# A change to a kernel

A Trainium2 kernel in raw Bass. Each change is traced through the code before it is run; then its result is given, and at the end why.

## The inputs

The reference program's inputs, by name, type and shape:

~~~text
x: float32 [8, 256, 256]
ctx_1024: float32 [8, 120, 256]
g_xattn: float32 [1]
g_ffn: float32 [1]
L0_xattn_w_q: float32 [256, 1024]
L0_xattn_w_kv: float32 [256, 2048]
L0_xattn_w_out: float32 [1024, 256]
L0_xattn_b_out: float32 [256]
L0_ffn_W1: float32 [8, 1024, 256]
L0_ffn_W2: float32 [8, 256, 1024]
L0_ffn_Wr: float32 [8, 256]
~~~

## The kernel

This version passes the check below. Parts that the changes do not touch are left out, as marked.

~~~python
from contextlib import ExitStack
import numpy as np
import concourse.bass as bass
from concourse import mybir
ALU = mybir.AluOpType
ACT = mybir.ActivationFunctionType
AX = mybir.AxisListType
F32 = mybir.dt.float32
F16 = mybir.dt.float16
BF16 = mybir.dt.bfloat16
I32 = mybir.dt.int32
U32 = mybir.dt.uint32
P = 128
B, N, D = 8, 256, 256
# ... lines 15 to 17 left out
E, DFF = 8, 1024
# ... lines 19 to 48 left out
PRODUCT_ORDER = (("Awq", 4), ("Q3", 2), ("X2T", -1), ("Q1", 2), ("LG", -1), ("FE", -2), ("Ka", 2), ("Vb", 1), ("OT0a", 0),
                 ("MT1", 1), ("OT1b", 0), ("Kb", 2), ("A3", 2), ("OT0b", 0), ("Q2", 2), ("RK", -1), ("PJ1", 0),
                 ("FL", -30), ("XT", 3), ("PJ0", 0), ("Actx", 3), ("MT0", 2), ("Awk", 3), ("AM", 2), ("OT1a", 1),
                 ("Va", 2), ("Q0", 3),)
FULL_ORDER = (("Awq", 4), ("Q3", 2), ("X2T", -1), ("Q1", 2), ("LG", -1), ("FE", -2), ("Ka", 2), ("Vb", 1), ("OT0a", 0),
              ("MT1", 1), ("OT1b", 0), ("Kb", 2), ("A3", 2), ("OT0b", 0), ("Q2", 2), ("RK", -1), ("FL", -30),
              ("PJ1", 0), ("XT", 3), ("PJ0", 0), ("Actx", 3), ("MT0", 2), ("Awk", 3), ("AM", 2), ("OT1a", 1), ("Va", 2),
              ("Q0", 3),)
HIGH_ORDER = (("Q3", 1), ("Q1", 1), ("Ka", 1), ("Vb", 0), ("OT0a", -1), ("OT1b", -1), ("OT0b", -1), ("Kb", 1),
              ("Q2", 1), ("XT", 2), ("OT1a", 0), ("Va", 1), ("Q0", 2),)
FREE_ORDER = (("OT0b", -1), ("RK", -2), ("Q2", 1), ("PJ1", -1), ("XT", 2), ("PJ0", -1), ("Awk", 2), ("MT0", 1),
              ("AM", 1), ("OT1a", 0), ("Awq", 3), ("Va", 1), ("Q0", 2), ("Q3", 2), ("X2T", -1), ("Actx", 3), ("Q1", 2),
# ... lines 61 to 78 left out
        self.before = {}
# ... lines 80 to 114 left out
def build(nc, x, ctxT, wq, wkv, wo, bo, gx, gf, w1, w2, wr, out, xn2_dram, table, w1_dram):
    ctx = ExitStack()
    with ctx:
# ... lines 118 to 437 left out
        def _(pool):
# ... lines 439 to 504 left out
            def p_low(b, u, h):
                if not 0 <= b < B:
                    return
                g = UNITS * b + u
                pool.wait_ge(exp_done[h], g + 1)
                pool.tensor_tensor(pT[g % 2][:, 1, h, :], pT32[:, h, :], pT[g % 2][:, 0, h, :],
                                   ALU.subtract).then_inc(pT_low[h], 1)
            def residual(b, t):
                if not 0 <= b < B:
                    return
                pool.wait_ge(xres_in[t], 16 * (b + 1))
                if b == 0:
                    pool.wait_ge(tanh_done, 2)
                pool.tensor_tensor(xres[t][:], xres[t][:], bout[:], ALU.add).then_inc(xb_done[t], 1)
            def scatter(b, t):
# ... lines 520 to 528 left out
            def norm2_factors(b):
# ... lines 530 to 544 left out
            def split_low(q, i, k):
# ... lines 546 to 571 left out
            def find_rows(b, late):
# ... lines 573 to 589 left out
                    for i in range(NT):
                        pool.wait_ge(xn2_out[i], 16 * ((B if t else EARLY_B) + 1))
                if t >= XG:
                    pool.wait_ge(xs_full, t - XG + 1)
                pool.indirect_dma_start(out=xg[t % XG][:], out_offset=None, in_=xn2_dram[0:rows],
                                        in_offset=bass.IndirectOffsetOnAxis(row_of[:, t:t + 1], 0)).then_inc(xg_in[t % XG], 16)
            def add(t):
                rows = EARLY_B * N if t < EARLY else T + P
                if t in (0, EARLY):
                    for i in range(NT):
                        pool.wait_ge(x2_out[i], 16 * ((B if t else EARLY_B) + i))
                most = 16 * ((t + 1) // 2)
                if t in (1, 2):
                    pool.wait_ge(y_added[1 - t % 2], most)
                elif t:
                    if t in (3, EARLY):
                        pool.wait_ge(turns_done, 1 + (t == EARLY))
                    turn = pool.value_load(add_wait[0:1, t:t + 1], min_val=most - 16, max_val=most)
                    pool.wait_ge(y_added[1 - t % 2], turn)
                    pool.tensor_tensor(turn_over[:, t:t + 1], row_id[:], row_id[:], ALU.mult)
                if t >= 2:
                    pool.wait_ge(y_added[t % 2], 16 * (t // 2))
                pool.wait_ge(y_done, t + 1)
                pool.indirect_dma_start(out=out[0:rows], out_offset=bass.IndirectOffsetOnAxis(row_of[:, t:t + 1], 0),
                                        in_=yt[t % XG][:], in_offset=None, compute_op=ALU.add).then_inc(y_added[t % 2], 16)
            def tile_gather(b, t):
                if b == B - 1:
                    gather(t)
# ... lines 618 to 673 stand in the diff
                add(t)
        @block.scalar
        def _(act):
            act.dma_start(tg[:, 0:1], gx.unsqueeze(0).to_broadcast((P, 1))).then_inc(small_in, 16)
            act.dma_start(tg[:, 1:2], gf.unsqueeze(0).to_broadcast((P, 1))).then_inc(small_in, 16)
            act.dma_start(bout[:], bo.unsqueeze(0).to_broadcast((P, D))).then_inc(small_in, 16)
            act.dma_start(wrs[:], wr).then_inc(small_in, 16)
            def tanh_gates(b):
                if b == 0:
                    act.wait_ge(small_in, 64)
                    nc.scalar.activation(tg[:], tg[:], ACT.Tanh).then_inc(tanh_done, 1)
            def load_silu(b):
                if b == B - 1:
                    nc.scalar.activation(amax[:, 0:1], logit_scale[:], ACT.Silu)
            def weight_high(b, i, j):
                if b:
                    return
                lo, hi = PIECES[i][j]
                act.wait_ge(up_done[min(i, 3)], 1 if i < 3 else i - 2)
                nc.scalar.activation(half(i, 0, lo, hi), RAWS[i][:, :, lo:hi], ACT.Copy,
                                     scale=up[:, i:i + 1]).then_inc(w_high[i][j], 1)
            def bank_full(name, b):
                act.wait_ge(job_full, JOBS.fulled(name, b))
                return j_bank[JOBS.bank(name, b)]
            def x_high(b):
                if not 0 < b < B:
                    return
                if b > 1:
# ... lines 702 to 705 left out
            def k_high(b, i):
                if not 0 <= b < B:
                    return
                if b >= 2:
                    act.wait_ge(st_full, UNITS * (b - 2) + 2 * i + 2)
                src = bank_full("K" + "ab"[i], b)
                nc.scalar.activation(kT[b % 2][:, 0, 4 * i:4 * i + 4, :], src[:, 0:4 * M].rearrange("p (c m) -> p c m", m=M),
                                     ACT.Copy, scale=DOWN_KV).then_inc(job_high, 1)
            def v_high(b, i):
                if not 0 <= b < B:
                    return
                if b >= 2:
                    act.wait_ge(av_full, 2 * (UNITS * (b - 2) + 2 * i + 2))
                src = bank_full("V" + "ab"[i], b)
                nc.scalar.activation(v[b % 2][:, 0, 8 * i:8 * i + 8, 0:DH], src[0:M, :].rearrange("p (h d) -> p h d", d=DH),
                                     ACT.Copy, scale=DOWN_KV).then_inc(job_high, 1)
            def q_high(b, q):
                if not 0 <= b < B:
                    return
                if b >= 2:
                    act.wait_ge(st_full, UNITS * (b - 2) + 2 * (q // 2) + 2)
                src = bank_full(f"Q{q}", b)
                nc.scalar.activation(qT[b % 2][:, 0, 2 * q:2 * q + 2, :], src[:].rearrange("p (c n) -> p c n", c=2),
                                     ACT.Copy, scale=DOWN_Q).then_inc(job_high, 1)
            def o_high(b, t, i):
                if not 0 <= b < B:
                    return
                if b:
                    act.wait_ge(job_full, JOBS.fulled(f"PJ{t}", b - 1))
                src = bank_full(f"OT{t}" + "ab"[i], b)
                nc.scalar.activation(oT[t][:, 0, 4 * i:4 * i + 4, :], src[:].rearrange("p (c n) -> p c n", c=4),
                                     ACT.Copy).then_inc(job_high, 1)
            def exps(b, u, h):
# ... lines 739 to 752 left out
            def gate_ratio(b):
# ... lines 754 to 772 left out
            def norm2(b):
# ... lines 774 to 782 left out
            def weight_sum(q, i):
                if not 0 <= q < E:
                    return
                act.wait_ge(stage_in[i], 16 * (q + 1))
                if q or i:
                    act.wait_ge(amc_done, 2 * q + i)
                nc.scalar.activation(w2_part(E - 1, 1, 0, 2048), stage[i][:], ACT.Abs,
                                     accum_out=amc[:, 2 * q + i:2 * q + i + 1]).then_inc(amc_done, 1)
# ... lines 791 to 802 left out
            def weight_diagonals(q):
# ... lines 804 to 813 left out
            def split_high(q, i, k):
# ... lines 815 to 846 left out
                nc.scalar.activation(xsT[par][:, 0].rearrange("p k n -> p (k n)"), s_bank[par][:, 0:D],
                                     ACT.Copy, scale=UP_X).then_inc(xs_high, 1)
            def later(sem, t, a):
                count = t * 2 + a + 1 if isinstance(t, int) else act.to_reg(t * 2 + a + 1)
                act.wait_ge(tables_done, 1 if isinstance(t, int) and t < EARLY else 2)
                act.wait_ge(sem, count)
            def hidden(t, a, par):
                early = isinstance(t, int) and t < 2
                free = None if early else t * 2 + a - 3 if isinstance(t, int) else act.to_reg(t * 2 + a - 3)
                later(z_full, t, a)
                if not early:
                    act.wait_ge(h_low, free)
                elif t == 0 and a == 0:
                    act.wait_ge(st_full, UNITS * (B - 1))
                    act.wait_ge(max_full, 4 * (B - 1))
                    act.wait_ge(av_full, 2 * UNITS * (B - 1))
                cols = slice(512 * a, 512 * a + 512)
                nc.scalar.activation(hf[par][:, cols], z_bank[a][:], ACT.Silu,
                                     scale=z_scale[:, bass.ds(t, 1)]).then_inc(silu_done, 1)
                used = None if early else t - 1 if isinstance(t, int) else act.to_reg(t - 1)
                later(silu_done, t, a)
                if not early:
                    act.wait_ge(y_full, used)
                nc.scalar.activation(hT[par][:, 0, 4 * a:4 * a + 4, :], hf[par][:, cols].rearrange("p (c n) -> p c n", c=4),
                                     ACT.Copy, scale=h_scale[:, bass.ds(t, 1)]).then_inc(h_high, 1)
            def tile_high(b, t):
                if b == B - 1:
                    xs_part(t, t % 2)
# ... lines 875 to 890 stand in the diff
                split_high(p, 1, 0)
                k_high(p + 1, 0)
                v_high(p, 1)
                weight_high(p, 3, 1)
                o_high(p - 1, 0, 0)
                exps(p, 1, 0)
# ... lines 897 to 956 stand in the diff
                for a in range(2):
                    hidden(t, a, par)
            run_tiles(act, step)
        @block.vector
        def _(dve):
            chain = Chain(dve, dve_chain)
            for i in range(2):
                for h in range(2):
                    nc.vector.memset(v[i][:, h, :, DH:DH + 1], 1.0 - h).then_inc(zero_done, 1)
            for i in range(2):
                nc.vector.memset(nmp[i][:], 0.0).then_inc(zero_done, 1)
            nc.vector.memset(exp_bias[:], LN_UP_P).then_inc(zero_done, 1)
            nc.vector.memset(x2[1][:], 0.0).then_inc(spare_zero, 1)
            def constants(b):
                if b:
                    return
                dve.wait_ge(ident_done, IDENT)
                nc.vector.tensor_copy(identb[:], ident[:]).then_inc(zero_done, 1)
                for i in range(2):
                    chain.link(nc.vector.memset(entry[i][:], 0.0))
                chain.link(nc.vector.tensor_copy(base[0][:], seg[:]))
            def x_stats(b, part):
                if b:
                    return
                if part == 0:
                    dve.wait_ge(xin_in, 16)
                    src, t0, n, done = xin, 0, NT, stats0_done
# ... lines 984 to 1085 left out
            def v_low(b, i):
                if not 0 <= b < B:
                    return
                src = bank_high("V" + "ab"[i], b)
                low(v[b % 2][:, 1, 8 * i:8 * i + 8, 0:DH], src[0:M, :].rearrange("p (h d) -> p h d", d=DH),
                    v[b % 2][:, 0, 8 * i:8 * i + 8, 0:DH], DOWN_KV, job_free)
            def q_low(b, q):
                if not 0 <= b < B:
                    return
                src = bank_high(f"Q{q}", b)
                low(qT[b % 2][:, 1, 2 * q:2 * q + 2, :], src[:].rearrange("p (c n) -> p c n", c=2),
                    qT[b % 2][:, 0, 2 * q:2 * q + 2, :], DOWN_Q, job_free)
            def o_low(b, t, i):
                if not 0 <= b < B:
                    return
                src = bank_high(f"OT{t}" + "ab"[i], b)
                low(oT[t][:, 1, 4 * i:4 * i + 4, :], src[:].rearrange("p (c n) -> p c n", c=4), oT[t][:, 0, 4 * i:4 * i + 4, :],
                    1.0, job_free)
            def max_rows(b, hf):
                if not 0 <= b < B:
                    return
                if b:
                    dve.wait_ge(st_full, UNITS * (b - 1) + 2 * hf + 2)
                src = bank_full(f"MT{hf}", b)
                nc.vector.tensor_copy(mT[:, hf, :], src[:, 0:N]).then_inc(job_free, 1)
            def add_residual(b, t):
# ... lines 1112 to 1125 left out
            def norm2_rows(b):
                if not 0 <= b < B:
                    return
                if b:
                    dve.wait_ge(job_full, JOBS.fulled("LG", b - 1))
                src = bank_full("X2T", b)
                nc.vector.tensor_copy(xn2T[:].rearrange("p t k n -> p (t k n)"), src[:]).then_inc(job_free, 1)
            def weight_scales(q):
                if not 0 <= q < E:
                    return
                power, up2, src = pw12[:, :, q], upw[q % 2][:], bank_full("AM", q)
                nc.vector.tensor_reduce(power, src[:, 0:2 * (P + 1)].rearrange("p (i n) -> p i n", i=2), AX.X, ALU.max).then_inc(job_free, 1)
                dve.wait_ge(job_free, JOBS.freed("AM", q))
                chain.link(nc.vector.tensor_scalar(power.bitcast(U32), power.bitcast(U32), EXPONENT, None, ALU.bitwise_and))
                nc.vector.tensor_scalar(up2.bitcast(I32), power.bitcast(I32), -1.0, UP_W_OVER, ALU.mult, ALU.add).then_inc(upw_done, 1)
            def slots(b):
                if not 0 <= b < B:
                    return
                src = bank_full("RK", b)
                chain.link(nc.vector.tensor_tensor(slot_e[:], src[:, 0:2 * E].rearrange("p (t e) -> p t e", t=NT),
                                                   base[b % 2][:].unsqueeze(1).to_broadcast([P, NT, E]), ALU.add))
                nc.vector.tensor_tensor(base[1 - b % 2][:], src[:, 2 * E:3 * E], base[b % 2][:], ALU.add).then_inc(job_free, 1)
            def choose(b):
# ... lines 1149 to 1169 left out
            def route(b):
# ... lines 1171 to 1177 left out
                with nc.allow_low_precision(reason="slots are whole numbers below 2^24"):
# ... lines 1179 to 1185 left out
            def split_low(q, i, k):
# ... lines 1187 to 1194 left out
            def row_max(b, c):
# ... lines 1196 to 1213 left out
            def norm_o(b, u, t):
# ... lines 1215 to 1228 left out
            def count_tiles(b, late, stage):
                if b != (EARLY_B, B)[late] - 1:
                    return
                (count_of_each, count_before, place_tiles)[stage](b, late)
# ... lines 1233 to 1262 left out
            def tile_experts(b, late):
# ... lines 1264 to 1271 left out
            def add_turns(b, late):
# ... lines 1273 to 1289 left out
            def tile_scales(b, late, stage):
                if b != B - 1:
                    return
                (expert_scales, up_scales, down_scales)[stage](late)
# ... lines 1294 to 1313 left out
            def row_ids(b, late):
                if b != (EARLY_B, B)[late] - 1:
                    return
                src, c = bank_full(FOUND[late], b), part(late)
                nc.vector.tensor_copy(row_of[:, c], src[:, 0:c.stop - c.start]).then_inc(rows_done, 1)
                nc.vector.tensor_copy(gate_y[:, c], src[:, 64:64 + c.stop - c.start]).then_inc(job_free, 1)
            def tile_gates(b, late):
                if b != B - 1:
                    return
                c = part(late)
                dve.wait_ge(job_free, JOBS.freed(FOUND[late], (EARLY_B, B)[late] - 1))
                nc.vector.tensor_tensor(gate_y[:, c], gate_y[:, c], y_scale[:, c], ALU.mult).then_inc(tables_done, 1)
            def xs_rest(t, par):
                dve.wait_ge(xs_high, t + 1)
                nc.vector.scalar_tensor_tensor(out=xsT[par][:, 1].rearrange("p k n -> p (k n)"), in0=s_bank[par][:, 0:D],
                                               scalar=UP_X, in1=xsT[par][:, 0].rearrange("p k n -> p (k n)"), op0=ALU.mult,
                                               op1=ALU.subtract).then_inc(xs_low, 1)
            def h_split(t, a, par):
                dve.wait_ge(h_high, t * 2 + a + 1)
                nc.vector.scalar_tensor_tensor(out=hT[par][:, 1, 4 * a:4 * a + 4, :],
                                               in0=hf[par][:, 512 * a:512 * a + 512].rearrange("p (c n) -> p c n", c=4),
                                               scalar=h_scale[:, bass.ds(t, 1)], in1=hT[par][:, 0, 4 * a:4 * a + 4, :],
                                               op0=ALU.mult, op1=ALU.subtract).then_inc(h_low, 1)
            def y_gated(t, buf):
                dve.wait_ge(y_full, t + 1)
                if t >= XG:
                    dve.wait_ge(y_added[t % 2], 16 * ((t - XG) // 2 + 1))
                nc.vector.tensor_scalar(yt[buf][:], y_place(t), gate_y[:, bass.ds(t, 1)], None,
                                        ALU.mult).then_inc(y_done, 1)
            def tile_low(b, t):
                if b == B - 1:
                    xs_rest(t, t % 2)
            def tile_h_low(b, t, a):
                if b == B - 1:
                    h_split(t, a, t % 2)
# ... lines 1349 to 1476 stand in the diff
                for a in range(2):
                    h_split(t, a, par)
                y_gated(t - 1, (TILES - 2) % XG if last else (buf - 2) % XG)
            run_tiles(dve, step)
            y_gated(TILES - 1, (TILES - 1) % XG)
        @block.tensor
        def _(pe):
            pe.wait_ge(ident_done, IDENT)
            def three(out, lhs, rhs):
                n = len(lhs)
                for i in range(n):
                    for a, c in ((0, 0), (0, 1), (1, 0)):
                        ins = pe.matmul(out, lhs[i](a), rhs[i](c), start=(i == 0 and a + c == 0),
                                        stop=(i == n - 1 and a == 1))
                return ins
            def plain(out, lhs, rhs):
                for i in range(len(lhs)):
                    ins = pe.matmul(out, lhs[i], rhs[i], start=(i == 0), stop=(i == len(lhs) - 1))
                return ins
            def bank_free(name, b):
                if (name, b) in JOBS.before:
                    pe.wait_ge(job_free, JOBS.freed(*JOBS.before[name, b]))
                return j_bank[JOBS.bank(name, b)]
            def filler(n):
                for _ in range(n):
                    pe.matmul(o_bank[:, 0:P], onesb[:], onesb[:], start=True, stop=True)
            def spare(name, b, n):
                if b != B - 1:
                    return
                dst = bank_free(name, b)
                for _ in range(n):
                    pe.matmul(dst[:, 0:P], onesb[:], onesb[:], start=True, stop=True)
# ... lines 1509 to 1538 left out
            def v_product(b, i):
# ... lines 1540 to 1573 left out
            def o_T(b, t, i):
# ... lines 1575 to 1582 left out
            def max_T(b, hf):
                if not 0 <= b < B:
                    return
                dst = bank_free(f"MT{hf}", b)
                pe.wait_ge(max_read, 4 * b + 2 * hf + 2)
                for t in range(NT):
                    ins = pe.matmul(dst[:, t * P:(t + 1) * P], nmp[hf][:, t, :], identb[:], start=True, stop=True)
                ins.then_inc(job_full, 1)
# ... lines 1591 to 1606 left out
            def out_product(b, t, i):
# ... lines 1608 to 1621 left out
            def norm2_T(b):
# ... lines 1623 to 1631 left out
            def logits(b):
# ... lines 1633 to 1642 left out
            def ranks(b):
# ... lines 1644 to 1653 left out
            def row_scores(b, n):
# ... lines 1655 to 1672 left out
            def col_scores(b, u):
# ... lines 1674 to 1694 left out
            def values(b, u, t):
# ... lines 1696 to 1711 left out
            def find_T(b, late):
# ... lines 1713 to 1739 left out
                        pe.wait_ge(exp_done[h], UNITS * B)
                for q in range(4):
                    c = (4 * a + q) * P
                    ins = three(z_bank[a][:, q * P:(q + 1) * P],
                                [lambda p, kc=kc: w1_tile[buf][:, p, kc, c:c + P] for kc in range(KC)],
                                [lambda p, kc=kc: xsT[par][:, p, kc, :] for kc in range(KC)])
                ins.then_inc(z_full, 1)
            def down_product(e, t, par):
                pe.wait_ge(h_low, t * 2 + 2)
                if t == LISTED + 1:
                    pe.wait_ge(job_free, JOBS.n_free)
                if t:
                    pe.wait_ge(y_done, t - 1 if t > LISTED else t)
                ins = three(y_place(t), [lambda a, fc=fc: hT[par][:, a, fc, :] for fc in range(FC)],
                            [lambda a, fc=fc: w2s[:, bass.ds(e, 1), a, fc, :].rearrange("p e d -> p (e d)") for fc in range(FC)])
                ins.then_inc(y_full, 1)
            def tile_T(b, t):
                if b == B - 1:
                    rows_T(t, t % 2, t % XG, t // XG)
            def tile_up(b, t, a):
                if b == B - 1:
                    up_half(t, a, t % 2, t % XG, t // XG)
            def tile_down(b, t):
                if b != B - 1:
                    return
                if t == 0:
                    pe.wait_ge(experts_done, 1)
                    pe.wait_ge(norm_done, 2 * UNITS * B)
# ... lines 1768 to 1861 stand in the diff
                e_before = expert(t - 1) if t == LISTED else last_expert[0]
                last_expert[0] = expert(t)
                if not last:
                    rows_T(t + 1, 1 - par, buf, before)
                for a in range(2):
                    up_half(t, a, par, t % XG, t // XG)
                down_product(e_before, t - 1, 1 - par)
            run_tiles(pe, step)
            down_product(last_expert[0], TILES - 1, (TILES - 1) % 2)
INPUTS = ("x", "ctxT", "wq", "wkv", "wo", "bo", "gx", "gf", "w1", "w2", "wr")
def kernel(x, ctx_1024, g_xattn, g_ffn, L0_xattn_w_q, L0_xattn_w_kv, L0_xattn_w_out, L0_xattn_b_out, L0_ffn_W1, L0_ffn_W2,
           L0_ffn_Wr):
    import concourse.bacc as bacc
    from concourse.bass_utils import run_bass_kernel_spmd
    def rows(a, k):
        return np.asarray(a).reshape(k, P, -1).transpose(1, 0, 2)
    layout = {
        "x": np.asarray(x).reshape(T, D),
        "ctxT": np.asarray(ctx_1024).reshape(B * M, KC, P).transpose(2, 1, 0),
        "wq": rows(L0_xattn_w_q, KC),
        "wkv": rows(L0_xattn_w_kv, KC),
        "wo": rows(L0_xattn_w_out, IC),
        "bo": np.asarray(L0_xattn_b_out),
        "gx": np.asarray(g_xattn),
        "gf": np.asarray(g_ffn),
        "w1": np.asarray(L0_ffn_W1).reshape(E, DFF, KC, P).transpose(0, 3, 2, 1),
        "w2": np.asarray(L0_ffn_W2).reshape(E, D, FC, P).transpose(0, 3, 2, 1),
        "wr": np.asarray(L0_ffn_Wr).reshape(E, KC, P).transpose(2, 1, 0),
# ... lines 1890 to 1900 left out
~~~

## The check

Each version is built for the chip and then run in the instruction-level simulator with its race detector on. The run must end, and the outputs must be finite and agree with the reference within bounds. A version can fail by a data race, a semaphore race, a deadlock, NaN or inf, wrong values, a read of memory that it has not written, or a refusal by the build. The simulator fills memory that was never written with NaN and refuses most reads of bytes that still belong to an earlier tile.

## Change 1, to the kernel above

~~~diff
--- before.py
+++ after.py
@@ -618,56 +618,83 @@
             def tile_add(b, t):
                 if b == B - 1:
                     add(t)
-            for p in range(-8, B + 3):
+            for p in range(-8, 0):
                 p_low(p + 6, 2, 1)
                 scatter(p + 4, 1)
                 norm2_factors(p + 5)
                 p_low(p + 6, 3, 0)
-                tile_add(p + 4, 2)
                 p_low(p + 6, 3, 1)
-                find_rows(p + 4, 0)
                 split_low(p + 7, 0, 1)
-                tile_gather(p + 6, 2)
                 split_low(p + 7, 0, 3)
                 norm_factors(p + 8, 0)
                 p_low(p + 7, 0, 0)
-                tile_add(p + 1, 4)
-                find_rows(p + 4, 1)
-                tile_gather(p + 6, 3)
-                tile_add(p + 4, 3)
-                tile_add(p + 1, 5)
                 p_low(p + 7, 0, 1)
-                tile_gather(p + 7, 0)
-                tile_gather(p + 7, 1)
-                tile_gather(p + 4, 9)
-                tile_add(p + 5, 0)
                 constants(p + 8)
                 split_low(p + 7 if p else E, 1, 2)
-                tile_add(p, 7)
                 split_low(p + 7 if p else E, 1, 3)
                 p_low(p + 7, 1, 0)
-                tile_gather(p + 6, 4)
                 p_low(p + 7, 1, 1)
-                tile_gather(p + 1, 12)
-                tile_add(p + 1, 6)
-                tile_gather(p + 1, 13)
-                tile_add(p - 3, 8)
                 norm_factors(p + 8, 1)
-                tile_gather(p + 5, 6)
-                tile_gather(p + 5, 7)
-                tile_gather(p + 4, 10)
                 weight_low(p + 8, 0, 0)
                 residual(p + 6, 1)
-                tile_gather(p + 6, 5)
-                tile_add(p + 5, 1)
                 residual(p + 6, 0)
                 norm_factors(p + 7, 2)
                 p_low(p + 7, 2, 0)
-                split_low(E - 1 if p == 0 else E, 1, 2)
-                split_low(E - 1 if p == 0 else E, 1, 3)
-                tile_gather(p + 5, 8)
                 scatter(p + 5, 0)
-                tile_gather(p + 2, 11)
+            p_low(6, 2, 1)
+            scatter(4, 1)
+            norm2_factors(5)
+            p_low(6, 3, 0)
+            p_low(6, 3, 1)
+            find_rows(4, 0)
+            split_low(7, 0, 1)
+            split_low(7, 0, 3)
+            p_low(7, 0, 0)
+            p_low(7, 0, 1)
+            tile_gather(7, 0)
+            tile_gather(7, 1)
+            p_low(7, 1, 0)
+            p_low(7, 1, 1)
+            residual(6, 1)
+            residual(6, 0)
+            p_low(7, 2, 0)
+            split_low(7, 1, 2)
+            split_low(7, 1, 3)
+            scatter(5, 0)
+            p_low(7, 2, 1)
+            scatter(5, 1)
+            norm2_factors(6)
+            p_low(7, 3, 0)
+            p_low(7, 3, 1)
+            tile_gather(7, 2)
+            tile_gather(7, 3)
+            tile_gather(7, 4)
+            residual(7, 1)
+            tile_gather(7, 5)
+            residual(7, 0)
+            scatter(6, 0)
+            scatter(6, 1)
+            norm2_factors(7)
+            tile_add(7, 0)
+            tile_gather(7, 6)
+            tile_gather(7, 7)
+            tile_add(7, 1)
+            tile_gather(7, 8)
+            scatter(7, 0)
+            scatter(7, 1)
+            tile_add(7, 2)
+            find_rows(7, 1)
+            tile_add(7, 3)
+            tile_gather(7, 9)
+            tile_gather(7, 10)
+            tile_gather(7, 11)
+            tile_add(7, 4)
+            tile_add(7, 5)
+            tile_gather(7, 12)
+            tile_add(7, 6)
+            tile_gather(7, 13)
+            tile_add(7, 7)
+            tile_add(7, 8)
             for t in range(LISTED - 1, TILES):
                 if t + XG + 1 < TILES:
                     gather(t + XG + 1)
@@ -875,16 +902,12 @@
             def tile_hidden(b, t, a):
                 if b == B - 1:
                     hidden(t, a, t % 2)
-            for p in range(-2, B + 21):
-                tile_hidden(p - 1, 0, 0)
+            for p in range(-2, 6):
                 norm2(p - 2)
-                tile_hidden(p - 14, 8, 0)
                 split_high(p, 1, 1)
                 weight_high(p + 1, 1, 0)
-                tile_hidden(p - 2, 2, 1)
                 q_high(p + 1, 3)
                 weight_max(p + 1, 3)
-                tile_hidden(p - 1, 0, 1)
                 exps(p, 0, 0)
                 q_high(p + 1, 1)
                 exps(p, 0, 1)
@@ -897,60 +920,116 @@
                 o_high(p - 1, 1, 1)
                 norm_x(p + 2)
                 exps(p, 1, 1)
-                tile_hidden(p - 21, 9, 1)
                 weight_high(p + 1, 1, 1)
-                tile_high(p - 8, 6)
                 weight_high(p + 1, 2, 0)
                 o_high(p - 1, 0, 1)
-                tile_high(p - 2, 4)
-                tile_hidden(p - 8, 4, 1)
                 k_high(p + 1, 1)
                 gate_ratio(p - 2)
-                tile_high(p - 21, 10)
                 weight_high(p, 4, 0)
                 weight_high(p, 4, 1)
-                tile_high(p - 1, 2)
-                tile_hidden(p - 13, 7, 1)
                 tanh_gates(p - 1)
                 q_high(p + 1, 2)
                 exps(p, 2, 0)
                 exps(p, 2, 1)
                 weight_sum(p + 1, 0)
                 x_high(p + 2)
-                tile_hidden(p - 8, 5, 0)
-                tile_hidden(p - 3, 3, 0)
                 weight_sum(p + 1, 1)
                 weight_diagonals(p + 1)
                 exps(p, 3, 0)
-                tile_hidden(p - 1, 1, 0)
                 weight_high(p + 1, 3, 0)
-                tile_hidden(p - 1, 1, 1)
                 weight_max(p + 2, 1)
-                tile_high(p, 0)
-                tile_hidden(p - 10, 6, 1)
                 exps(p, 3, 1)
-                tile_high(p - 13, 9)
-                tile_hidden(p - 10, 7, 0)
                 weight_high(p + 2, 0, 0)
                 weight_high(p + 2, 2, 1)
                 split_high(p + 1, 0, 0)
-                tile_high(p, 1)
-                tile_high(p - 1, 3)
-                tile_hidden(p - 19, 8, 1)
-                load_silu(p)
                 o_high(p, 1, 0)
                 v_high(p + 1, 0)
-                tile_hidden(p - 20, 9, 0)
-                tile_hidden(p - 1, 2, 0)
                 split_high(p + 1, 0, 1)
-                tile_hidden(p - 6, 3, 1)
-                tile_high(p - 5, 5)
                 q_high(p + 2, 0)
-                tile_hidden(p - 8, 5, 1)
-                tile_high(p - 9, 8)
-                tile_high(p - 8, 7)
-                tile_hidden(p - 8, 6, 0)
-                tile_hidden(p - 7, 4, 0)
+            norm2(4)
+            split_high(6, 1, 1)
+            q_high(7, 3)
+            exps(6, 0, 0)
+            q_high(7, 1)
+            exps(6, 0, 1)
+            split_high(6, 1, 0)
+            k_high(7, 0)
+            v_high(6, 1)
+            o_high(5, 0, 0)
+            exps(6, 1, 0)
+            o_high(5, 1, 1)
+            exps(6, 1, 1)
+            o_high(5, 0, 1)
+            k_high(7, 1)
+            gate_ratio(4)
+            q_high(7, 2)
+            exps(6, 2, 0)
+            exps(6, 2, 1)
+            weight_sum(7, 0)
+            weight_sum(7, 1)
+            weight_diagonals(7)
+            exps(6, 3, 0)
+            exps(6, 3, 1)
+            split_high(7, 0, 0)
+            o_high(6, 1, 0)
+            v_high(7, 0)
+            split_high(7, 0, 1)
+            norm2(5)
+            split_high(7, 1, 1)
+            exps(7, 0, 0)
+            exps(7, 0, 1)
+            split_high(7, 1, 0)
+            v_high(7, 1)
+            o_high(6, 0, 0)
+            exps(7, 1, 0)
+            o_high(6, 1, 1)
+            exps(7, 1, 1)
+            o_high(6, 0, 1)
+            gate_ratio(5)
+            exps(7, 2, 0)
+            exps(7, 2, 1)
+            exps(7, 3, 0)
+            tile_high(7, 0)
+            exps(7, 3, 1)
+            tile_high(7, 1)
+            load_silu(7)
+            o_high(7, 1, 0)
+            tile_hidden(7, 0, 0)
+            norm2(6)
+            tile_hidden(7, 0, 1)
+            o_high(7, 0, 0)
+            o_high(7, 1, 1)
+            o_high(7, 0, 1)
+            gate_ratio(6)
+            tile_high(7, 2)
+            tile_hidden(7, 1, 0)
+            tile_hidden(7, 1, 1)
+            tile_high(7, 3)
+            tile_hidden(7, 2, 0)
+            norm2(7)
+            tile_hidden(7, 2, 1)
+            tile_high(7, 4)
+            gate_ratio(7)
+            tile_hidden(7, 3, 0)
+            tile_high(7, 5)
+            tile_hidden(7, 3, 1)
+            tile_hidden(7, 4, 0)
+            tile_high(7, 6)
+            tile_hidden(7, 4, 1)
+            tile_hidden(7, 5, 0)
+            tile_hidden(7, 5, 1)
+            tile_high(7, 7)
+            tile_hidden(7, 6, 0)
+            tile_high(7, 8)
+            tile_hidden(7, 6, 1)
+            tile_hidden(7, 7, 0)
+            tile_hidden(7, 7, 1)
+            tile_high(7, 9)
+            tile_hidden(7, 8, 0)
+            tile_hidden(7, 8, 1)
+            tile_hidden(7, 9, 0)
+            tile_hidden(7, 9, 1)
+            tile_high(7, 10)
             def step(t, par, buf, before, last):
                 if not last:
                     xs_part(t + 1, 1 - par)
@@ -1349,128 +1428,184 @@
             def tile_gated(b, t):
                 if b == B - 1:
                     y_gated(t, t % XG)
-            for p in range(-3, B + 25):
+            for p in range(-3, 6):
                 x_stats(p + 3, 0)
-                tile_scales(p, 0, 0)
                 first_context(p + 1, 1)
-                tile_h_low(p - 6, 3, 0)
                 o_low(p - 1, 0, 1)
-                tile_low(p - 7, 6)
                 slots(p - 2)
                 out_scale(p - 1)
-                tile_scales(p, 0, 1)
-                tile_low(p - 3, 5)
                 route(p - 2)
-                tile_h_low(p - 24, 9, 0)
                 q_low(p + 1, 2)
-                tile_experts(p - 8, 1)
                 norm_o(p, 1, 0)
-                tile_h_low(p - 1, 0, 1)
                 weight_max(p + 3, 2)
                 row_max(p + 1, 1)
-                tile_scales(p, 0, 2)
                 add_residual(p - 1, 1)
-                tile_scales(p - 21, 1, 0)
-                tile_h_low(p - 22, 8, 0)
                 x_low(p + 2)
-                tile_low(p - 21, 8)
-                tile_gates(p, 0)
                 add_residual(p - 1, 0)
-                tile_low(p - 1, 2)
-                count_tiles(p - 7, 1, 2)
-                tile_h_low(p - 1, 1, 0)
-                tile_h_low(p - 1, 1, 1)
-                tile_h_low(p - 6, 3, 1)
                 weight_low(p + 1, 2, 0)
-                tile_h_low(p - 7, 5, 0)
-                count_tiles(p - 2, 0, 0)
                 attn_scales(p + 2, 1)
-                tile_h_low(p - 9, 6, 0)
                 norm_o(p, 1, 1)
                 weight_low(p, 3, 0)
-                count_tiles(p - 2, 0, 1)
-                count_tiles(p - 2, 0, 2)
                 first_context(p + 2, 0)
                 max_rows(p + 1, 0)
                 weight_low(p, 4, 0)
                 x_stats(p + 2, 1)
                 weight_max(p + 3, 0)
                 weight_scales(p + 1)
-                tile_scales(p - 21, 1, 1)
                 weight_low(p + 1, 1, 0)
                 weight_low(p + 1, 2, 1)
-                count_tiles(p - 6, 1, 0)
-                count_tiles(p - 6, 1, 1)
-                tile_low(p, 0)
                 score_scale(p + 2)
                 norm_o(p, 2, 0)
                 row_max(p + 1, 2)
-                tile_low(p, 1)
                 norm_o(p, 2, 1)
                 weight_low(p, 4, 1)
-                tile_gated(p - 3, 2)
                 split_low(p + 1, 0, 0)
                 o_low(p, 1, 0)
-                tile_gated(p - 24, 8)
-                tile_gated(p - 1, 0)
                 attn_scales(p + 3, 2)
                 v_low(p + 1, 0)
-                tile_h_low(p, 0, 0)
                 norm_o(p, 3, 0)
                 q_low(p + 2, 0)
-                tile_low(p - 1, 3)
-                tile_h_low(p - 1, 2, 0)
                 split_low(p + 1, 0, 2)
-                tile_gated(p - 23, 7)
                 q_low(p + 2, 3)
                 weight_max(p + 2, 4)
-                tile_low(p - 21, 9)
                 x_stats(p + 1, 2)
                 norm2_rows(p - 1)
-                tile_low(p - 9, 7)
-                tile_h_low(p - 21, 7, 0)
                 weight_low(p, 3, 1)
-                tile_gated(p - 21, 6)
                 attn_scales(p + 3, 0)
                 norm_o(p, 3, 1)
-                tile_gated(p - 1, 1)
                 q_low(p + 2, 1)
-                tile_h_low(p - 11, 6, 1)
-                tile_h_low(p - 6, 4, 0)
                 choose(p - 1)
                 row_max(p + 1, 3)
-                row_ids(p - 2, 0)
-                tile_experts(p - 2, 0)
                 k_low(p + 2, 0)
-                tile_h_low(p - 6, 4, 1)
                 v_low(p + 1, 1)
                 o_low(p, 0, 0)
-                tile_h_low(p - 22, 8, 1)
-                row_ids(p - 22, 1)
                 constants(p + 3)
                 norm_o(p + 1, 0, 0)
                 split_low(p + 1, 1, 1)
-                tile_h_low(p - 1, 2, 1)
-                tile_h_low(p - 21, 7, 1)
-                tile_h_low(p - 24, 9, 1)
-                tile_h_low(p - 7, 5, 1)
-                tile_gates(p - 23, 1)
-                add_turns(p - 24, 1)
-                tile_low(p - 25, 10)
                 o_low(p, 1, 1)
                 attn_scales(p + 2, 3)
                 max_rows(p + 1, 1)
                 split_low(p + 1, 1, 0)
                 row_max(p + 2, 0)
                 norm_o(p + 1, 0, 1)
-                tile_gated(p - 7, 4)
-                tile_low(p - 1, 4)
-                add_turns(p - 1, 0)
                 weight_low(p + 2, 1, 1)
                 k_low(p + 2, 1)
-                tile_gated(p - 6, 3)
-                tile_scales(p - 22, 1, 2)
-                tile_gated(p - 10, 5)
+            o_low(5, 0, 1)
+            slots(4)
+            route(4)
+            q_low(7, 2)
+            norm_o(6, 1, 0)
+            row_max(7, 1)
+            add_residual(5, 1)
+            add_residual(5, 0)
+            count_tiles(4, 0, 0)
+            norm_o(6, 1, 1)
+            count_tiles(4, 0, 1)
+            count_tiles(4, 0, 2)
+            max_rows(7, 0)
+            weight_scales(7)
+            norm_o(6, 2, 0)
+            row_max(7, 2)
+            norm_o(6, 2, 1)
+            split_low(7, 0, 0)
+            o_low(6, 1, 0)
+            v_low(7, 0)
+            norm_o(6, 3, 0)
+            split_low(7, 0, 2)
+            norm2_rows(5)
+            norm_o(6, 3, 1)
+            choose(5)
+            row_max(7, 3)
+            row_ids(4, 0)
+            tile_experts(4, 0)
+            v_low(7, 1)
+            o_low(6, 0, 0)
+            norm_o(7, 0, 0)
+            split_low(7, 1, 1)
+            o_low(6, 1, 1)
+            max_rows(7, 1)
+            split_low(7, 1, 0)
+            norm_o(7, 0, 1)
+            tile_scales(7, 0, 0)
+            o_low(6, 0, 1)
+            slots(5)
+            tile_scales(7, 0, 1)
+            route(5)
+            norm_o(7, 1, 0)
+            tile_scales(7, 0, 2)
+            add_residual(6, 1)
+            tile_gates(7, 0)
+            add_residual(6, 0)
+            norm_o(7, 1, 1)
+            tile_low(7, 0)
+            norm_o(7, 2, 0)
+            tile_low(7, 1)
+            norm_o(7, 2, 1)
+            o_low(7, 1, 0)
+            tile_h_low(7, 0, 0)
+            norm_o(7, 3, 0)
+            norm2_rows(6)
+            norm_o(7, 3, 1)
+            choose(6)
+            o_low(7, 0, 0)
+            o_low(7, 1, 1)
+            o_low(7, 0, 1)
+            slots(6)
+            route(6)
+            tile_h_low(7, 0, 1)
+            add_residual(7, 1)
+            add_residual(7, 0)
+            tile_low(7, 2)
+            tile_h_low(7, 1, 0)
+            tile_h_low(7, 1, 1)
+            tile_gated(7, 0)
+            tile_low(7, 3)
+            tile_h_low(7, 2, 0)
+            norm2_rows(7)
+            tile_gated(7, 1)
+            choose(7)
+            tile_h_low(7, 2, 1)
+            tile_low(7, 4)
+            add_turns(7, 0)
+            slots(7)
+            route(7)
+            tile_low(7, 5)
+            tile_gated(7, 2)
+            tile_h_low(7, 3, 0)
+            tile_h_low(7, 3, 1)
+            count_tiles(7, 1, 0)
+            count_tiles(7, 1, 1)
+            tile_h_low(7, 4, 0)
+            tile_h_low(7, 4, 1)
+            tile_gated(7, 3)
+            tile_low(7, 6)
+            count_tiles(7, 1, 2)
+            tile_h_low(7, 5, 0)
+            tile_h_low(7, 5, 1)
+            tile_gated(7, 4)
+            tile_experts(7, 1)
+            tile_h_low(7, 6, 0)
+            tile_low(7, 7)
+            tile_gated(7, 5)
+            tile_h_low(7, 6, 1)
+            tile_scales(7, 1, 0)
+            tile_low(7, 8)
+            tile_scales(7, 1, 1)
+            tile_low(7, 9)
+            tile_h_low(7, 7, 0)
+            tile_gated(7, 6)
+            tile_h_low(7, 7, 1)
+            tile_h_low(7, 8, 0)
+            tile_h_low(7, 8, 1)
+            row_ids(7, 1)
+            tile_scales(7, 1, 2)
+            tile_gated(7, 7)
+            tile_gates(7, 1)
+            tile_h_low(7, 9, 0)
+            tile_gated(7, 8)
+            tile_h_low(7, 9, 1)
+            add_turns(7, 1)
+            tile_low(7, 10)
             def step(t, par, buf, before, last):
                 if not last:
                     xs_rest(t + 1, 1 - par)
@@ -1768,94 +1903,134 @@
                     for k in range(4):
                         pe.wait_ge(w2_low[k], E)
                 down_product(expert(t), t, t % 2)
-            for p in range(-4, B + 35):
+            for p in range(-4, 6):
                 attn_maxima(p + 4, 2)
-                tile_down(p - 1, 1)
                 values(p, 3, 0)
-                tile_T(p - 1, 5)
                 q_product(p + 2, 3)
                 norm2_T(p - 1)
                 q_product(p + 2, 1)
-                tile_up(p - 1, 2, 1)
                 values(p, 3, 1)
                 row_scores(p + 1, 3)
                 logits(p - 1)
-                find_T(p - 2, 0)
                 k_product(p + 2, 0)
                 v_product(p + 1, 1)
                 o_T(p, 0, 0)
-                tile_T(p - 13, 8)
-                tile_up(p - 15, 7, 1)
                 col_scores(p + 1, 1)
                 max_T(p + 1, 1)
-                tile_up(p - 8, 4, 0)
                 values(p + 1, 0, 0)
-                tile_up(p - 1, 3, 0)
                 o_T(p, 1, 1)
-                tile_up(p - 1, 3, 1)
-                tile_up(p - 14, 7, 0)
                 k_product(p + 2, 1)
-                tile_up(p - 9, 5, 0)
                 attn_maxima(p + 2, 3)
-                tile_up(p, 1, 1)
                 row_scores(p + 2, 0)
-                tile_T(p - 15, 9)
                 values(p + 1, 0, 1)
                 o_T(p, 0, 1)
                 q_product(p + 2, 2)
-                tile_T(p - 8, 6)
                 col_scores(p + 1, 2)
-                tile_T(p - 8, 7)
                 row_scores(p + 2, 1)
-                tile_down(p - 7, 2)
                 ranks(p - 1)
                 out_product(p, 1, 0)
                 values(p + 1, 1, 0)
-                tile_up(p - 13, 6, 0)
                 out_product(p, 1, 1)
                 x_T(p + 3)
-                tile_down(p - 35, 8)
-                tile_up(p - 13, 6, 1)
                 out_product(p, 0, 0)
-                tile_T(p - 35, 10)
-                tile_T(p, 2)
                 out_product(p, 0, 1)
-                tile_T(p, 3)
-                tile_down(p, 0)
-                tile_up(p - 8, 4, 1)
                 attn_maxima(p + 3, 0)
-                spare("OT1a", p + 1, 18)
                 values(p + 1, 1, 1)
-                tile_up(p - 30, 9, 0)
-                find_T(p - 30, 1)
-                tile_down(p - 29, 6)
                 col_scores(p + 1, 3)
-                tile_up(p - 29, 8, 1)
                 row_scores(p + 2, 2)
-                tile_T(p + 1, 0)
                 max_T(p + 2, 0)
-                tile_T(p + 1, 1)
-                tile_up(p, 2, 0)
-                tile_up(p - 27, 8, 0)
-                tile_down(p - 8, 3)
-                tile_down(p - 13, 5)
                 attn_maxima(p + 3, 1)
-                tile_T(p, 4)
-                spare("OT1a", p + 1, 44)
                 values(p + 1, 2, 0)
                 weight_maxima(p + 2)
-                tile_up(p + 1, 0, 0)
                 o_T(p + 1, 1, 0)
-                tile_down(p - 34, 7)
                 v_product(p + 2, 0)
-                tile_up(p + 1, 0, 1)
-                tile_down(p - 12, 4)
-                tile_up(p - 34, 9, 1)
-                tile_up(p - 9, 5, 1)
                 values(p + 1, 2, 1)
-                tile_up(p + 1, 1, 0)
                 q_product(p + 3, 0)
                 col_scores(p + 2, 0)
+            values(6, 3, 0)
+            norm2_T(5)
+            values(6, 3, 1)
+            row_scores(7, 3)
+            logits(5)
+            find_T(4, 0)
+            v_product(7, 1)
+            o_T(6, 0, 0)
+            col_scores(7, 1)
+            max_T(7, 1)
+            values(7, 0, 0)
+            o_T(6, 1, 1)
+            values(7, 0, 1)
+            o_T(6, 0, 1)
+            col_scores(7, 2)
+            ranks(5)
+            out_product(6, 1, 0)
+            values(7, 1, 0)
+            out_product(6, 1, 1)
+            out_product(6, 0, 0)
+            out_product(6, 0, 1)
+            spare('OT1a', 7, 18)
+            values(7, 1, 1)
+            col_scores(7, 3)
+            tile_T(7, 0)
+            tile_T(7, 1)
+            spare('OT1a', 7, 44)
+            values(7, 2, 0)
+            tile_up(7, 0, 0)
+            o_T(7, 1, 0)
+            tile_up(7, 0, 1)
+            values(7, 2, 1)
+            tile_up(7, 1, 0)
+            values(7, 3, 0)
+            norm2_T(6)
+            values(7, 3, 1)
+            logits(6)
+            o_T(7, 0, 0)
+            o_T(7, 1, 1)
+            tile_up(7, 1, 1)
+            o_T(7, 0, 1)
+            ranks(6)
+            out_product(7, 1, 0)
+            out_product(7, 1, 1)
+            out_product(7, 0, 0)
+            tile_T(7, 2)
+            out_product(7, 0, 1)
+            tile_T(7, 3)
+            tile_down(7, 0)
+            tile_up(7, 2, 0)
+            tile_T(7, 4)
+            tile_down(7, 1)
+            tile_T(7, 5)
+            norm2_T(7)
+            tile_up(7, 2, 1)
+            logits(7)
+            tile_up(7, 3, 0)
+            tile_up(7, 3, 1)
+            ranks(7)
+            tile_down(7, 2)
+            tile_up(7, 4, 0)
+            tile_T(7, 6)
+            tile_T(7, 7)
+            tile_up(7, 4, 1)
+            tile_down(7, 3)
+            tile_up(7, 5, 0)
+            tile_up(7, 5, 1)
+            tile_down(7, 4)
+            tile_T(7, 8)
+            tile_up(7, 6, 0)
+            tile_up(7, 6, 1)
+            tile_down(7, 5)
+            tile_up(7, 7, 0)
+            tile_up(7, 7, 1)
+            tile_T(7, 9)
+            tile_up(7, 8, 0)
+            tile_down(7, 6)
+            tile_up(7, 8, 1)
+            tile_up(7, 9, 0)
+            find_T(7, 1)
+            tile_down(7, 7)
+            tile_up(7, 9, 1)
+            tile_down(7, 8)
+            tile_T(7, 10)
             pe.wait_ge(experts_done, 2)
             last_expert = [None]
             def step(t, par, buf, before, last):
~~~

### Trace

1. The diff, hunk by hunk.
 - Pool: `range(-8, B + 3)` becomes `range(-8, 0)` without the tile calls, then 53 explicit calls stand for trips 0 to 10. It touches gathers, adds, `pT_low`, `xb_done`, and the `xg`/`y_added` queues.
 - ACT: `range(-2, B + 21)` becomes `range(-2, 6)` plus a list for trips 6 to 28. It touches `job_high`, `silu_done`, `h_high`, `xs_high`.
 - DVE: `range(-3, B + 25)` becomes `range(-3, 6)` plus a list for trips 6 to 32. It touches `job_free`, `h_low`, `y_done`, `tables_done`, `rows_done`.
 - PE: `range(-4, B + 35)` becomes `range(-4, 6)` plus a list for trips 6 to 42. It touches `job_full`, `z_full`, `y_full` and the job banks.
 - No buffer, shape, wait or function body changes. The question is whether each queue keeps its calls and their order.

2. Pool, kept loop: is a live call lost for p from -8 to -1? The removed tile calls have b = p+7 at most, so 6, and `tile_add` and `tile_gather` need `b == B - 1` = 7. The `split_low(E - 1 if p == 0 else E, ...)` pair runs only at p = 0; for p < 0 it gets q = 8. The kept `split_low(p + 7 if p else E, 1, 2)` always takes p+7 there. The removed `find_rows(p + 4, 0)` has b up to 3. The body of `find_rows` is left out, but its companions `row_ids` and `count_tiles` fire at `(EARLY_B, B)[late] - 1`, and all new lists place that batch at 4.

3. Pool, trip 0 by hand from the old body: p_low(6,2,1), scatter(4,1), norm2_factors(5), p_low(6,3,0), p_low(6,3,1), find_rows(4,0), split_low(7,0,1), split_low(7,0,3), p_low(7,0,0), p_low(7,0,1), gathers 0 and 1, p_low(7,1,0), p_low(7,1,1), residual(6,1), residual(6,0), p_low(7,2,0), split_low(7,1,2), split_low(7,1,3), scatter(5,0). The new list has the same sequence. One old call is missing: `norm_factors(p + 7, 2)` is norm_factors(7,2). Is it live? Its body is left out. It has parts 0, 1, 2, in parallel with `x_stats` parts 0, 1, 2, which opens with `if b: return`. Nothing printed makes it live at b = 7.

4. Pool, trips 1 to 10.
 - Trip 1: p_low(7,2,1), scatter(5,1), norm2_factors(6), p_low(7,3,0), p_low(7,3,1), gathers 2, 3, 4, residual(7,1), gather 5, residual(7,0), scatter(6,0).
 - Trip 2: scatter(6,1), norm2_factors(7), add 0, gathers 6, 7, add 1, gather 8, scatter(7,0).
 - Trip 3: scatter(7,1), add 2, find_rows(7,1), add 3, gathers 9, 10.
 - Trip 5: gather 11. Trip 6: add 4, add 5, gather 12, add 6, gather 13. Trip 7: add 7. Trip 10: add 8.
 The list agrees call for call, so the `y_added` waits inside `add` meet the same earlier increments.

5. ACT, kept loop: for p ≤ 5, `tile_high(p, 0)` and `load_silu(p)` reach b = 5 at most, short of 7; every other removed tile call has a smaller b. The six lines between the hunks (split_high(p,1,0) to exps(p,1,0)) remain in the loop, so their trips 6 to 8 must appear in the list.

6. ACT, trips 6 and 7. Trip 6 gives norm2(4), split_high(6,1,1), q_high(7,3), exps(6,0,0), q_high(7,1), exps(6,0,1), split_high(6,1,0), k_high(7,0), v_high(6,1), o_high(5,0,0), exps(6,1,0), o_high(5,1,1), exps(6,1,1), o_high(5,0,1), k_high(7,1), gate_ratio(4), q_high(7,2), and so on to split_high(7,0,1). The unprinted-in-diff calls are all there. q_high(8,0) falls to `if not 0 <= b < B`. Trip 7 ends exps(7,3,0), tile_high 0, exps(7,3,1), tile_high 1, load_silu(7), o_high(7,1,0), as listed. weight_sum(8,...) returns, since `0 <= q < E` fails.

7. ACT, later trips. Trip 8: hidden(0,0), norm2(6), hidden(0,1), o_high(7,0,0), (7,1,1), (7,0,1), gate_ratio(6), high 2, hidden(1,0), hidden(1,1), high 3, hidden(2,0). Trip 9: norm2(7), hidden(2,1), high 4, gate_ratio(7). Trips 10 to 17: hidden(3,0); high 5; hidden(3,1); hidden(4,0); high 6, hidden(4,1), (5,0), (5,1), high 7, hidden(6,0); high 8; hidden(6,1), (7,0). Trips 20 to 28: hidden(7,1), high 9; (8,0); (8,1); (9,0); (9,1), high 10. The list matches to its end.

8. DVE, trip 6: o_low(5,0,1), slots(4), route(4), q_low(7,2), norm_o(6,1,0), row_max(7,1), add_residual(5,1), (5,0), count_tiles(4,0,0), norm_o(6,1,1), the two other count stages, max_rows(7,0), weight_scales(7), through row_ids(4,0), tile_experts(4,0), to norm_o(7,0,1). Equal. Dropped calls such as x_stats(7,2) return by `if b`; first_context(7,1) and out_scale(5) have bodies left out, and their forms are of the set-up kind.

9. DVE, trips 7 to 9: tile_scales(7,0,0) stands before o_low(6,0,1), stage 1 after slots(5), stage 2 after norm_o(7,1,0), tile_gates(7,0) between the two residuals. Trip 8 ends h_low(2,1), low 4, add_turns(7,0); trip 9 is slots(7), route(7). `add_turns`' guard is left out; were it batch 4, `turns_done` would never rise, but nothing printed says so and `tile_scales` and `tile_gates` use `b == B - 1`.

10. DVE, trips 10 to 32: low 5, gated 2; trip 13 h_low(3,0), (3,1), counts 0 and 1, h_low(4,0), (4,1), gated 3; trip 14 low 6, count 2, h_low(5,0), (5,1), gated 4; experts; h_low(6,0), low 7; gated 5; h_low(6,1); trip 28 scales 0, low 8, scales 1, low 9, h_low(7,0), gated 6, h_low(7,1); trip 29 h_low(8,0), (8,1), row_ids(7,1), scales 2; trip 30 gated 7, gates; trip 31 h_low(9,0), gated 8, h_low(9,1), add_turns(7,1); trip 32 low 10. No swap found.

11. PE, trips 6 to 8. Trip 6 runs values(6,3,0) to out_product(6,0,1), spare 18, values(7,1,1), col_scores(7,3), T 0, T 1, spare 44, values(7,2,0), up(0,0), o_T(7,1,0), up(0,1), values(7,2,1), up(1,0). Trip 7 runs to T 2, out_product(7,0,1), T 3, down 0, up(2,0), T 4. Trip 8: down 1, T 5, norm2_T(7), up(2,1), logits(7), up(3,0), up(3,1), ranks(7). The list agrees. `spare` returns for b other than 7, so trips up to 5 lose nothing, and `bank_free` still follows the unchanged JOBS order.

12. PE, last trips: down 2; up(4,0), T 6, T 7, up(4,1), down 3; up(5,0), (5,1); down 4; T 8, up(6,0), (6,1), down 5; up(7,0); (7,1), T 9; up(8,0); down 6, up(8,1); up(9,0), find_T(7,1); down 7, up(9,1); down 8, T 10. Identical. The Trainium skill says matmuls start and complete in program order, and that program order is kept.

13. Weighing: all four live sequences appear unchanged, so semaphore counts and PSUM bank hand-overs should be those of the passing version. The riskiest omission is norm_factors(7,2), with the other set-up calls whose guards are left out; the printed sibling `if b: return` in `x_stats` is the closest closing line. No fault is found, so the forecast is a pass.

Verdict before the run: it passes the check (chance of passing: 96 in 100).

### Result

The version passed the check.

## Why change 1 passed

A near version deadlocked:

~~~text
DeadlockException: Deadlock detected!
simulate(): machine quiescent with 14 timeline(s) still parked — deadlock:
  Core 0: ACT is stuck at I-3123 (Activation, kernel.py:839): amc_done (Sem180) is 14 and must be >= 16. Everything found on this core that adds to it has run; ACT I-3018 (Activation, kernel.py:816) is the last in program order.
  Core 0: DVE is stuck at I-5149 (TensorReduce, kernel.py:1214): job_full (Sem151) is 147 and must be >= 148. PE I-9842 (Matmult, kernel.py:1729) would add 1, but PE is stuck at it; 26 more instructions would add to it.
  Cor
~~~

From that version to this one:

~~~diff
--- before.py
+++ after.py
@@ -966,4 +966,6 @@
             exps(6, 2, 0)
             exps(6, 2, 1)
+            weight_sum(7, 0)
+            weight_sum(7, 1)
             weight_diagonals(7)
             exps(6, 3, 0)
~~~

The pass holds because each engine keeps its live calls in the old order, so every wait finds the increments it found before. The case that the near version shows is the ACT list for trip 6. The old loop reached `weight_sum(p + 1, 0)` and `weight_sum(p + 1, 1)` with q = 7, its last valid q. The kept `range(-2, 6)` stops at q = 6, so the list must supply `weight_sum(7, 0)` and `weight_sum(7, 1)`.

Each ends in `.then_inc(amc_done, 1)`. Experts 0 to 6 give 14, and the two listed calls (waiting for 14 and 15) bring it to 16.

The near version differs only by lacking those two lines. Its message fits: `amc_done (Sem180) is 14 and must be >= 16`, and everything that adds to it has run. The stuck ACT instruction is likely in `weight_diagonals(7)`, the next call, whose body is left out. ACT being in-order, everything behind it stops. DVE (`job_full` 147 of 148) and PE are likely parked as a consequence, since PE itself is stuck.

The rule comes from the code and the message: a wait for a count needs every call that contributes to it.

On a chip. No chip run of this version is shown, and a pass in the simulator leaves that open.

The trace in hindsight. The forecast was right, by comparing each queue's calls. Step 6 decided it, but it passed over the two `weight_sum(7, ...)` calls with "and so on" and never counted `amc_done` to 16.
False: step 1, "53 explicit calls": the Pool list has 54. Step 3, "One old call is missing": trip 0 also drops `norm_factors(8, 0)`, `constants(8)`, `norm_factors(8, 1)`, `weight_low(8, 0, 0)` and `find_rows(4, 1)`. Step 5, "every other removed tile call has a smaller b": `tile_high(p, 1)` also reaches 5. Step 6, "The unprinted-in-diff calls are all there": `weight_high(6, 3, 1)` is not listed, which its `if b: return` makes harmless.
Steps 2, 3, 8 and 9 rested on left-out bodies (`find_rows`, `norm_factors`, `first_context`, `out_scale`, `add_turns`). The pass settles that none of those omissions breaks the check.

To carry over. When a guarded loop is unrolled into explicit calls, evaluate each old call's offset at every dropped trip, and total each semaphore's increments against the last wait on it, here `amc_done` reaching 16.
